# A change to a kernel

A Trainium2 kernel in Tile for eight cores. Each change is traced through the code before it is run; then its result is given, and at the end why.

## The inputs

From the reference program:

~~~python
kernel_name = 'mk_xattn_ffn_d1_seqx_r8_1ece05'
~~~

The reference program's inputs, by name, type and shape, before any split over the cores:

~~~text
x: bfloat16 [16, 256, 128]
ctx_768: bfloat16 [16, 64, 96]
L0_xattn_Wq: bfloat16 [128, 128]
L0_xattn_bq: bfloat16 [128]
L0_xattn_Wk: bfloat16 [96, 128]
L0_xattn_bk: bfloat16 [128]
L0_xattn_Wv: bfloat16 [96, 128]
L0_xattn_bv: bfloat16 [128]
L0_xattn_Wo: bfloat16 [128, 128]
L0_xattn_bo: bfloat16 [128]
L0_ffn_gate_w: bfloat16 [64, 128]
L0_ffn_gate_bias: bfloat16 [64]
L0_ffn_eg_w: bfloat16 [64, 64, 128]
L0_ffn_eu_w: bfloat16 [64, 64, 128]
L0_ffn_ed_w: bfloat16 [64, 128, 64]
L0_ffn_sg_w: bfloat16 [128, 128]
L0_ffn_su_w: bfloat16 [128, 128]
L0_ffn_sd_w: bfloat16 [128, 128]
~~~

## The kernel

This version passes the check below. Lines that stand in the diff are not repeated here, as marked.

~~~python
import contextlib
import ml_dtypes
import numpy as np
import concourse.bass as bass
from concourse import mybir
BF = mybir.dt.bfloat16
F32 = mybir.dt.float32
I32 = mybir.dt.int32
ACT = mybir.ActivationFunctionType
ALU = mybir.AluOpType
AX = mybir.AxisListType
ENG = mybir.EngineType
RG = [list(range(8))]
SHARD = ("core_a", "core_b", "hbm")
# ... lines 15 to 20 stand in the diff
    return {
        "x": (SHARD, None, None),
        "ctx_768": (SHARD, None, None),
        "L0_ffn_eg_w": (SHARD, None, None),
        "L0_ffn_eu_w": (SHARD, None, None),
        "L0_ffn_ed_w": (SHARD, None, None),
    }
C_ID, C_SEL, C_ONE, C_M4, C_IO, C_TL, C_TU, C_EC, C_H, C_END = 0, 128, 384, 448, 452, 516, 580, 644, 646, 662
def _consts():
    c = np.zeros((128, C_END), np.float32)
    c[:, C_ID : C_ID + 128] = np.eye(128)
    for r in range(4):
        for hh in range(4):
            pp, s2 = divmod(hh, 2)
            o = C_SEL + pp * 128 + s2 * 64
            c[32 * r + hh, o : o + 64] = -1.0
    for p in range(128):
        s2 = p // 64
        for pp in range(2):
            o = C_ONE + pp * 32 + pp * 16 + s2 * 8
            c[p, o : o + 8] = 1.0
        c[p, C_M4 + (p % 32) // 8] = 1.0
        c[p, C_H + p // 8] = 1.0
    c[:, C_IO : C_IO + 64] = np.arange(64)[None]
    e = np.arange(64)
    c[:64, C_TL : C_TL + 64] = e[None, :] < e[:, None]
    c[:64, C_TU : C_TU + 64] = e[:, None] < e[None, :]
    c[:64, C_EC] = 128 * e
    c[:, C_EC + 1] = 1.0
    return c.astype(ml_dtypes.bfloat16)
def bc(ap, dim, n):
    shape = list(ap.shape)
    shape[dim] = n
    return ap.broadcast_to(shape)
def kernel(tc, ins, outs):
    nc = tc.nc
    out = outs[0]
    const_d = nc.inline_tensor(_consts(), name="kconst")
    x, ctx = ins["x"], ins["ctx_768"]
    with tc.sbuf_pool(name="sb", bufs=1) as sb:
        nc.scalar.preload_act_table_set("natural_log_exp_and_others")
        xs = sb.tile([128, 2, 2, 128], BF, name="xs")
        gu_raw = sb.tile([128, 8, 128], BF, name="gu_raw")
        d_raw = sb.tile([128, 8, 64], BF, name="d_raw")
        ctx_s = sb.tile([128, 96], BF, name="ctx_s")
        cst = sb.tile([128, C_END], BF, name="cst")
        wq = sb.tile([128, 128], BF, name="wq")
        wk = sb.tile([96, 128], BF, name="wk")
        wv = sb.tile([96, 128], BF, name="wv")
        wo = sb.tile([128, 128], BF, name="wo")
        bqk = sb.tile([128, 2], BF, name="bqk")
        rows = sb.tile([1, 2, 128], BF, name="rows")
        sh_raw = sb.tile([128, 3, 128], BF, name="sh_raw")
        gw_raw = sb.tile([64, 128], BF, name="gw_raw")
        gb = sb.tile([128, 64], BF, name="gb")
        gbc = sb.tile([64, 1], BF, name="gbc")
        sp = nc.sync.dma_start
        sp(out=xs[:].rearrange("p b j h -> p b (j h)"), in_=x.rearrange("b (p j) h -> p b (j h)", j=2))
        sp(out=cst[:], in_=const_d[:, :])
        sp(out=ctx_s[:], in_=ctx.rearrange("b s c -> (b s) c"))
        sp(out=wk[:], in_=ins["L0_xattn_Wk"][:, :])
        sp(out=bqk[:, 1:2], in_=ins["L0_xattn_bk"].rearrange("(p o) -> p o", o=1))
        sp(out=wq[:], in_=ins["L0_xattn_Wq"][:, :])
        sp(out=bqk[:, 0:1], in_=ins["L0_xattn_bq"].rearrange("(p o) -> p o", o=1))
        sp(out=gu_raw[0:64], in_=ins["L0_ffn_eg_w"].rearrange("e i h -> i e h"))
        sp(out=gu_raw[64:128], in_=ins["L0_ffn_eu_w"].rearrange("e i h -> i e h"))
        sp(out=d_raw[:], in_=ins["L0_ffn_ed_w"].rearrange("e h i -> h e i"))
        sp(out=wv[:], in_=ins["L0_xattn_Wv"][:, :])
        sp(out=rows[:, 0], in_=ins["L0_xattn_bv"].rearrange("(o p) -> o p", o=1))
        sp(out=rows[:, 1], in_=ins["L0_xattn_bo"].rearrange("(o p) -> o p", o=1))
        sp(out=wo[:], in_=ins["L0_xattn_Wo"][:, :])
        sp(out=gw_raw[:], in_=ins["L0_ffn_gate_w"][:, :])
        for i, n in enumerate(("sg", "su", "sd")):
            sp(out=sh_raw[:, i], in_=ins[f"L0_ffn_{n}_w"][:, :])
# ... lines 95 to 102 stand in the diff
        nc.vector.memset(vbd[:], 0.0)
# ... lines 104 to 125 stand in the diff
        rank = sb.tile([64, 1], F32, name="rank")
        agu = all_gu[:].rearrange("p r f -> p (r f)")
        ad = all_d[:].rearrange("p r f -> p (r f)")
        def gather_gu(w, off, j, s2):
            return nc.gpsimd.tensor_copy(w[:, j, :, s2], agu[:, bass.ds(off, 128)].rearrange("p (g i) -> p g i", g=2))
# ... lines 131 to 137 stand in the diff
                return px.tile(shape, dt, name=name, tag=tag, bufs=1)
            V, A, T = nc.vector, nc.scalar, nc.tensor
            x2 = px.tile([128, 4, 128], F32, name="x2")
            x2f = x2[:].rearrange("p t h -> p (t h)")
# ... lines 142 to 172 stand in the diff
                    T.transpose(xT_ps[:, 128 * j : 128 * j + 128], xn[:, 2 * b + j], ident)
                V.tensor_copy(xT[:, half(b)], xT_ps[:])
                q_ps = ring([128, 256], F32, "q_ps")
                T.matmul(q_ps[:], wq[:], xT[:, half(b)], start=True, stop=True)
                A.activation(qT[:, half(b)], q_ps[:], ACT.Identity, bias=bqk[:, 0:1])
                V.tensor_tensor(kbd[:, b], bc(kT[:, b].unsqueeze(1), 1, 4), bc(cst[:, C_M4 : C_M4 + 4].unsqueeze(2), 2, 64), ALU.mult)
            pT = sb.tile([128, 2, 4, 2, 256], BF, name="pT")
            def scores_T(b, r, m=None):
                rr = slice(32 * r, 32 * r + 32)
                e_ps = ring([128, 2, 256], F32, "e_ps")
                for pp in range(2):
                    T.matmul(e_ps[:, pp], kbd[rr, b, 2 * pp : 2 * pp + 2].rearrange("p h k -> p (h k)"), qT[rr, half(b)], start=True, stop=m is None, tile_position=(32 * r, 0))
                    if m is not None:
                        T.matmul(e_ps[:, pp], cst[rr, C_SEL + 128 * pp : C_SEL + 128 * pp + 128], m[rr, half(b)], start=False, stop=True, tile_position=(32 * r, 0))
                A.activation(pT[:, b, r], e_ps[:], ACT.Exp, scale=SCALE)
            for r in range(4):
                scores_T(0, r)
            gbf = sb.tile([64, 1], F32, name="gbf")
            r_gt = sb.tile([64, 64], F32, name="r_gt")
            r_eq = sb.tile([64, 64], F32, name="r_eq")
            prm = sb.tile([64, 64], BF, name="prm")
            ix_i = sb.tile([1, 64], I32, name="ix_i")
            rk = sb.tile([64, 1], F32, name="rk")
            qk_m = sb.tile([128, 2], F32, name="qk_m")
# ... lines 197 to 274 stand in the diff
                mT = sb.tile([128, 512], BF, name="mT")
                V.memset(m_sb[:], 0.0)
                for b in range(2):
                    for r in range(4):
                        rr = slice(32 * r, 32 * r + 32)
                        s_ps = ring([128, 2, 256], F32, "s_ps")
                        for j in range(2):
                            t = 2 * b + j
                            T.matmul(s_ps[:, j], qT[rr, 128 * t : 128 * t + 128], kbd[rr, b].rearrange("p h k -> p (h k)"), start=True, stop=True, tile_position=(32 * r, 0))
                        V.tensor_reduce(m_sb[:, 2 * b : 2 * b + 2, r, 0:4], s_ps[:].rearrange("p j (h k) -> p j h k", h=4), AX.X, ALU.max)
                    mT_ps = one("r", [128, 256], BF, "mT_ps")
                    for j in range(2):
                        T.transpose(mT_ps[:, 128 * j : 128 * j + 128], m_sb[:, 2 * b + j].rearrange("p r c -> p (r c)"), ident)
# ... lines 288 to 309 stand in the diff
            g8 = sb.tile([128, 4, 8], F32, name="g8")
            gk = sb.tile([128, 4, 8], F32, name="gk")
            ms = sb.tile([128, 4, 64], F32, name="ms")
            t8 = sb.tile([128, 4, 8], F32, name="t8")
            ssum = sb.tile([128, 4], F32, name="ssum")
            rsum = sb.tile([128, 4], F32, name="rsum")
# ... lines 316 to 322 stand in the diff
                x2T[b] = ring([128, 256], BF, "x2T_ps")
                for j in range(2):
                    T.transpose(x2T[b][:, 128 * j : 128 * j + 128], xn2[:, 2 * b + j], ident)
            def logits(b):
                V.tensor_copy(x2h[:, half(b)], x2T[b][:])
                lg = one("c" if b == 0 else "moe", [128, 2, 64], F32, "lg")
# ... lines 329 to 341 stand in the diff
                for t in (2 * b, 2 * b + 1):
                    V.max(g8[:, t], gm[:, t])
            def r_gk(b):
                V.tensor_tensor(gk[:, bt(b)], gm[:, bt(b)], bc(g8[:, bt(b), 3:4], 2, 8), ALU.is_ge)
            def r_ms(b):
                V.tensor_tensor(ms[:, bt(b)].rearrange("p t (g e) -> p (t g) e", g=8), sc[:, bt(b)].rearrange("p t (g e) -> p (t g) e", g=8), bc(gk[:, bt(b)].rearrange("p t g -> p (t g)").unsqueeze(2), 2, 8), ALU.mult)
            def r_t8(b):
                for t in (2 * b, 2 * b + 1):
                    V.max(t8[:, t], ms[:, t])
            def r_sum(b):
                V.tensor_reduce(ssum[:, bt(b)], t8[:, bt(b), 0:6], AX.X, ALU.add)
            def r_sel(b):
                for t in (2 * b, 2 * b + 1):
                    V.scalar_tensor_tensor(sel[:, t], ms[:, t], t8[:, t, 5:6], ms[:, t], ALU.is_ge, ALU.mult)
            def r_eps(b):
                V.tensor_scalar(ssum[:, bt(b)], ssum[:, bt(b)], 1e-8, None, ALU.add)
            def r_rec(b):
                V.reciprocal(rsum[:, bt(b)], ssum[:, bt(b)])
            def r_comb(b):
                for t in (2 * b, 2 * b + 1):
                    A.activation(comb[:, t], sel[:, t], ACT.Copy, scale=rsum[:, t : t + 1])
            def r_combT(b):
                cbT_ps = one("r", [64, 256], BF, "cbT_ps")
# ... lines 365 to 414 stand in the diff
            r_gm(1)
# ... lines 416 to 421 stand in the diff
            r_sum(0)
            r_sel(0)
# ... lines 424 to 450 stand in the diff
                    for t in range(4):
                        T.matmul(lt[:, 0:1], comb[:, t], cst[:, C_EC + 1 : C_EC + 2], start=(t == 0), stop=(t == 3))
                    V.scalar_tensor_tensor(act_f[:], lt[:, 0:1], 0.0, rk[:], ALU.is_gt, ALU.mult)
                    V.tensor_copy(act_b[:], act_f[:])
                if j == 1:
# ... lines 456 to 510 stand in the diff
                    late_pair(k)
                    if k + 1 < NLATE:
                        with nc.If(n > 2 * (k + 1)):
                            late(k + 1)
                        for eng in (nc.gpsimd, nc.tensor, nc.scalar, nc.vector, nc.sync):
# ... lines 516 to 530 stand in the diff
                cc.remote_dma_broadcast_einops(allres[:], res[:], remote_sem=cc.sems[0], repeat="R p f -> S p R f")
                cc.wait_inc(cc.sems[0], 16, acquire=[allres[:]])
            nc.sync.dma_start(
                out=out.rearrange("(r b) (p j) h -> p r b (j h)", b=2, j=2),
                in_=allres[:].rearrange("p r (b f) -> p r b f", b=2))
~~~

## The check

Each version is built for the chip and then run in the instruction-level simulator with its race detector on. The run must end, and the outputs must be finite and agree with the reference within bounds. A version can fail by a data race, a semaphore race, a deadlock, NaN or inf, wrong values, a read of memory that it has not written, or a refusal by the build. The simulator fills memory that was never written with NaN and refuses most reads of bytes that still belong to an earlier tile. Tile gives a tile its slot at its first write; tiles of one tag take their slots in the order in which the code first writes them, while other ready work may be reordered; a deadlock over slots is found when the kernel is built.

## Change 1, to the kernel above

~~~diff
--- before.py
+++ after.py
@@ -15,6 +15,8 @@
 SCALE = 1.0 / float(np.sqrt(8.0))
 NFIX = 8
 NLATE = 32 - NFIX
+NPRE = 4
+NPOOL = 2
 LIMIT = 60.0
 SAFE = "the value is a sum of one-hot products with a table of valid offsets"
 def input_shard_spec():
@@ -95,8 +97,6 @@
         nc.gpsimd.dma_start(out=gb[:], in_=bc(ins["L0_ffn_gate_bias"].rearrange("(o e) -> o e", o=1), 0, 128))
         nc.gpsimd.dma_start(out=gbc[:], in_=ins["L0_ffn_gate_bias"].rearrange("(p o) -> p o", o=1))
         ident = cst[:, C_ID : C_ID + 128]
-        eps = sb.tile([128, 1], F32, name="eps")
-        nc.vector.memset(eps[:], 1e-5)
         ones1 = sb.tile([1, 128], BF, name="ones1")
         nc.vector.memset(ones1[:], 1.0)
         vbd = sb.tile([128, 2, 8, 32], BF, name="vbd")
@@ -104,22 +104,21 @@
         combT = sb.tile([128, 512], BF, name="combT")
         nc.vector.memset(combT[64:128], 0.0)
         ex = sb.tile([128, NFIX, 2, 64], BF, name="ex")
-        nc.gpsimd.memset(ex[64:128], 0.0)
-        exl = sb.tile([128, NLATE, 2, 64], BF, name="exl")
-        nc.gpsimd.memset(exl[64:128], 0.0)
+        nc.vector.memset(ex[64:128], 0.0)
+        prm2 = sb.tile([128, 48], BF, name="prm2")
+        nc.vector.memset(prm2[64:128], 0.0)
         biasp = sb.tile([128, 64], F32, name="biasp")
         my_gu = sb.tile([128, 1024], BF, name="my_gu")
         my_d = sb.tile([128, 1024], BF, name="my_d")
         all_gu = sb.tile([128, 8, 1024], BF, name="all_gu")
         all_d = sb.tile([128, 8, 1024], BF, name="all_d")
         w_gu = sb.tile([128, NFIX, 2, 2, 64], BF, name="w_gu")
+        w_gul = sb.tile([128, NLATE, 2, 2, 64], BF, name="w_gul")
         w_d = sb.tile([128, NFIX, 128], BF, name="w_d")
-        w_gul = sb.tile([128, NLATE, 2, 2, 64], BF, name="w_gul")
         w_dl = sb.tile([128, NLATE, 128], BF, name="w_dl")
         shT = sb.tile([128, 448], BF, name="shT")
         x2h = sb.tile([128, 512], BF, name="x2h")
         res = sb.tile([128, 512], BF, name="res")
-        moe_h = sb.tile([128, 512], BF, name="moe_h")
         allres = sb.tile([128, 8, 512], BF, name="allres")
         cnt_i = sb.tile([1, 2], I32, name="cnt_i")
         late_i = sb.tile([1, 48], I32, name="late_i")
@@ -131,7 +130,7 @@
         def gather_d(w, off, j, s2):
             ps = slice(64 * s2, 64 * s2 + 64)
             return nc.gpsimd.tensor_copy(w[ps, j], ad[ps, bass.ds(off, 128)])
-        with tc.psum_pool(name="px", bufs=1) as px, tc.sbuf_pool(name="sm", bufs=1) as sm, tc.manual_schedule(engines={ENG.PE, ENG.Activation, ENG.DVE, ENG.SP}):
+        with tc.psum_pool(name="px", bufs=1) as px, tc.sbuf_pool(name="sm", bufs=1) as sm, tc.manual_schedule(engines={ENG.PE, ENG.Activation, ENG.DVE, ENG.SP, ENG.Pool}):
             def ring(shape, dt, name):
                 return px.tile(shape, dt, name=name, tag="s", bufs=4)
             def one(tag, shape, dt, name):
@@ -142,31 +141,36 @@
             def half(b):
                 return slice(256 * b, 256 * b + 256)
             def ln_tiles(n, name):
-                return [sb.tile([128, n] + sfx, F32, name=k + name) for k, sfx in (("st", [6]), ("mv", [2]), ("rs", []))]
+                return [sb.tile([128, n] + sfx, F32, name=k + name) for k, sfx in (("st", [6]), ("mv", [2]), ("rs", []), ("nb", []))]
             def rstd(rs, mv):
-                A.activation(rs[:], mv[:, :, 1], ACT.Ln, bias=eps[:])
-                A.activation(rs[:], rs[:], ACT.Exp, scale=-0.5)
+                nc.gpsimd.tensor_scalar(rs[:], mv[:, :, 1], 1e-5, -0.5, ALU.add, ALU.pow)
+            def shift(nb, rs, mv):
+                V.scalar_tensor_tensor(nb[:], mv[:, :, 0], -1.0, rs[:], ALU.mult, ALU.mult)
             T.matmul(x2f, ident, xs[:].rearrange("p b j h -> p (b j h)"), start=True, stop=True, skip_group_check=True)
-            st1, mv1, rs1 = ln_tiles(4, "a")
-            for t in range(4):
-                V.bn_stats(st1[:, t], xs[:, t // 2, t % 2])
-            for t in range(4):
-                V.bn_aggr(mv1[:, t], st1[:, t])
-            rstd(rs1, mv1)
-            cT_ps = one("r", [96, 128], BF, "cT_ps")
-            T.transpose(cT_ps[:], ctx_s[:], ident)
-            cT = sb.tile([96, 2, 2, 64], BF, name="cT")
-            V.tensor_copy(cT[:], bc(cT_ps[:].rearrange("c (b s) -> c b s", b=2).unsqueeze(2), 2, 2))
-            k_ps = one("c", [128, 2, 64], F32, "k_ps")
-            T.matmul(k_ps[:], wk[:], cT[:, :, 0], start=True, stop=True)
-            kT = sb.tile([128, 2, 64], BF, name="kT")
-            A.activation(kT[:], k_ps[:], ACT.Identity, bias=bqk[:, 1:2])
+            ln1 = [ln_tiles(2, f"a{b}") for b in range(2)]
             xn = sb.tile([128, 4, 128], BF, name="xn")
             xT = sb.tile([128, 512], BF, name="xT")
             qT = sb.tile([128, 512], BF, name="qT")
             kbd = sb.tile([128, 2, 4, 64], BF, name="kbd")
-            for t in range(4):
-                V.tensor_scalar(xn[:, t], xs[:, t // 2, t % 2], mv1[:, t, 0:1], rs1[:, t : t + 1], ALU.subtract, ALU.mult)
+            for b in range(2):
+                st, mv, rs, nb = ln1[b]
+                for j in range(2):
+                    V.bn_stats(st[:, j], xs[:, b, j])
+                for j in range(2):
+                    V.bn_aggr(mv[:, j], st[:, j])
+                rstd(rs, mv)
+                shift(nb, rs, mv)
+                if b == 0:
+                    cT_ps = one("r", [96, 128], BF, "cT_ps")
+                    T.transpose(cT_ps[:], ctx_s[:], ident)
+                    cT = sb.tile([96, 2, 2, 64], BF, name="cT")
+                    V.tensor_copy(cT[:], bc(cT_ps[:].rearrange("c (b s) -> c b s", b=2).unsqueeze(2), 2, 2))
+                    k_ps = one("c", [128, 2, 64], F32, "k_ps")
+                    T.matmul(k_ps[:], wk[:], cT[:, :, 0], start=True, stop=True)
+                V.tensor_scalar(xn[:, 2 * b], xs[:, b, 0], mv[:, 0, 0:1], rs[:, 0:1], ALU.subtract, ALU.mult)
+                A.activation(xn[:, 2 * b + 1], xs[:, b, 1], ACT.Identity, bias=nb[:, 1:2], scale=rs[:, 1:2])
+            kT = sb.tile([128, 2, 64], BF, name="kT")
+            A.activation(kT[:], k_ps[:], ACT.Identity, bias=bqk[:, 1:2])
             for b in range(2):
                 xT_ps = ring([128, 256], BF, "xT_ps")
                 for j in range(2):
@@ -197,78 +201,43 @@
             qk_b = sb.tile([128, 1], BF, name="qk_b")
             bnd = sb.tile([1, 1], F32, name="bnd")
             bnd_i = sb.tile([1, 1], I32, name="bnd_i")
-            tp = one("c", [128, 8, 128], BF, "tp")
+            tp = one("moe", [128, 8, 128], BF, "tp")
             for e in range(8):
                 T.transpose(tp[:, e], gu_raw[:, e], ident)
             V.tensor_reduce(qk_m[:, 1:2], kT[:].rearrange("p b s -> p (b s)"), AX.X, ALU.max, apply_absolute_value=True)
-            V.tensor_copy(gbf[:], gbc[:])
             V.tensor_reduce(qk_m[:, 0:1], qT[:], AX.X, ALU.max, apply_absolute_value=True)
-            V.tensor_scalar(r_gt[:], gb[0:64], gbf[:], None, ALU.is_gt)
-            V.scalar_tensor_tensor(r_eq[:], gb[0:64], gbf[:], cst[0:64, C_TL : C_TL + 64], ALU.is_equal, ALU.mult)
             V.tensor_tensor(qk_b[:], qk_m[:, 0:1], qk_m[:, 1:2], ALU.mult)
-            V.tensor_tensor(r_eq[:], r_eq[:], r_gt[:], ALU.add)
             V.tensor_copy(my_gu[:], tp[:].rearrange("p e f -> p (e f)"))
-            V.tensor_reduce(rank[:], r_eq[:], AX.X, ALU.add)
             bd_ps = one("r", [1, 16], F32, "bd_ps")
             T.matmul(bd_ps[:], qk_b[:], cst[:, C_H : C_H + 16], start=True, stop=True)
-            V.tensor_reduce(bnd[:], bd_ps[:], AX.X, ALU.max)
-            V.tensor_scalar(prm[:], cst[0:64, C_IO : C_IO + 64], rank[:], None, ALU.is_equal)
-            V.tensor_scalar(bnd_i[:], bnd[:], LIMIT / SCALE, None, ALU.is_gt)
             for r in range(2):
                 scores_T(1, r)
-            ix_ps = one("r", [1, 64], F32, "ix_ps")
-            T.matmul(ix_ps[:], cst[0:64, C_EC : C_EC + 1], prm[:], start=True, stop=True)
-            V.tensor_copy(ix_i[:], ix_ps[:])
+            v_ps = one("c", [128, 2, 128], F32, "v_ps")
             for b in range(2):
-                v_ps = one("c" if b else "r", [128, 128], F32, "v_ps")
-                T.matmul(v_ps[:], cT[:, b].rearrange("c u s -> c (u s)"), wv[:], start=True, stop=False)
-                T.matmul(v_ps[:], ones1[:], rows[:, 0], start=False, stop=True)
-                vv = v_ps[:].rearrange("k (r q d) -> k r q d", r=4, q=4)
+                T.matmul(v_ps[:, b], cT[:, b].rearrange("c u s -> c (u s)"), wv[:], start=True, stop=False)
+                T.matmul(v_ps[:, b], ones1[:], rows[:, 0], start=False, stop=True)
+            V.tensor_reduce(bnd[:], bd_ps[:], AX.X, ALU.max)
+            V.tensor_scalar(bnd_i[:], bnd[:], LIMIT / SCALE, None, ALU.is_gt)
+            for r in range(2, 4):
+                scores_T(1, r)
+            tp2 = one("r", [128, 8, 128], BF, "tp2")
+            for e in range(8):
+                for s2 in range(2):
+                    T.transpose(tp2[64 * s2 : 64 * s2 + 64, e], d_raw[:, e], ident)
+            for b in range(2):
+                vv = v_ps[:, b].rearrange("k (r q d) -> k r q d", r=4, q=4)
                 vb = vbd[:, b].rearrange("k p c -> k (p c)").rearrange("k (r z) -> k r z", r=4)
                 for s2 in range(2):
                     ps = slice(64 * s2, 64 * s2 + 64)
                     for pp in range(2):
                         o = pp * 48 + s2 * 8
                         V.tensor_copy(vb[ps, :, o : o + 8], vv[ps, :, 2 * pp + s2])
-            tp2 = one("moe", [128, 8, 128], BF, "tp2")
-            for e in range(8):
-                for s2 in range(2):
-                    T.transpose(tp2[64 * s2 : 64 * s2 + 64, e], d_raw[:, e], ident)
             V.tensor_copy(my_d[:], tp2[:].rearrange("p e f -> p (e f)"))
-            for r in range(2, 4):
-                scores_T(1, r)
-            nc.gpsimd.tensor_copy(ex[0:64], bc(prm[:, 0 : 2 * NFIX].rearrange("p (j s) -> p j s", s=2).unsqueeze(3), 3, 64))
             with tc.collective(replica_groups=RG, shared_outs=[all_gu[:], all_d[:]], sems=2) as cc:
                 cc.remote_dma_broadcast_einops(all_gu[:], my_gu[:], remote_sem=cc.sems[0], repeat="R p f -> S p R f")
                 cc.remote_dma_broadcast_einops(all_d[:], my_d[:], remote_sem=cc.sems[1], repeat="R p f -> S p R f")
                 cc.wait_inc(cc.sems[0], 16, acquire=[all_gu[:]])
                 cc.wait_inc(cc.sems[1], 16, acquire=[all_d[:]])
-            at = sb.tile([128, 512], BF, name="at")
-            rd = sb.tile([128, 512], F32, name="rd")
-            xn2 = sb.tile([128, 4, 128], BF, name="xn2")
-            ln2 = [ln_tiles(2, f"b{b}") for b in range(2)]
-            def attend(b):
-                od_ps = one("c" if b == 0 else "moe", [128, 2, 256], F32, "od_ps")
-                for pp in range(2):
-                    for r in range(4):
-                        T.matmul(od_ps[32 * r : 32 * r + 32, 1], cst[:, C_ONE + 32 * pp : C_ONE + 32 * pp + 32], pT[:, b, r, pp], start=(pp == 0), stop=(pp == 1), tile_position=(0, 32 * r))
-                for pp in range(2):
-                    for r in range(4):
-                        T.matmul(od_ps[32 * r : 32 * r + 32, 0], vbd[:, b, 2 * r + pp], pT[:, b, r, pp], start=(pp == 0), stop=(pp == 1), tile_position=(0, 32 * r))
-                A.activation(rd[:, half(b)], od_ps[:, 1], ACT.Ln)
-                A.activation(rd[:, half(b)], rd[:, half(b)], ACT.Exp, scale=-1.0)
-                V.tensor_tensor(at[:, half(b)], od_ps[:, 0], rd[:, half(b)], ALU.mult)
-            attend(0)
-            sT_ps = one("r", [128, 448], BF, "sT_ps")
-            for i in range(3):
-                T.transpose(sT_ps[:, 128 * i : 128 * i + 128], sh_raw[:, i], ident)
-            T.transpose(sT_ps[:, 384:448], gw_raw[:], cst[0:64, 0:64])
-            for t in range(4):
-                T.matmul(x2[:, t], ones1[:], rows[:, 1], start=False, stop=True, skip_group_check=True)
-            attend(1)
-            V.tensor_copy(shT[:], sT_ps[:])
-            V.tensor_copy(biasp[:], gb[:])
-            V.tensor_scalar(rk[:], rank[:], float(2 * NFIX), None, ALU.is_ge)
             _, (big,) = nc.values_load_multi_w_load_instructions(bnd_i[0:1, 0:1], min_val=0, max_val=1, skip_runtime_bounds_check_because=SAFE)
             with tc.If(big > 0):
                 m_sb = sb.tile([128, 4, 4, 32], BF, name="m_sb")
@@ -288,22 +257,63 @@
                     A.copy(mT[:, half(b)], mT_ps[:])
                     for r in range(4):
                         scores_T(b, r, mT)
-                    attend(b)
-            for b in range(2):
-                st, mv, rs = ln2[b]
-                for j in range(2):
-                    t = 2 * b + j
+            at = sb.tile([128, 512], BF, name="at")
+            rd = sb.tile([128, 512], F32, name="rd")
+            xn2 = sb.tile([128, 4, 128], BF, name="xn2")
+            ln2 = [ln_tiles(2, f"b{b}") for b in range(2)]
+            hold = {}
+            def attend(b):
+                od_ps = one("c" if b == 0 else "moe", [128, 2, 256], F32, "od_ps")
+                for pp in range(2):
+                    for r in range(4):
+                        T.matmul(od_ps[32 * r : 32 * r + 32, 1], cst[:, C_ONE + 32 * pp : C_ONE + 32 * pp + 32], pT[:, b, r, pp], start=(pp == 0), stop=(pp == 1), tile_position=(0, 32 * r))
+                for pp in range(2):
+                    for r in range(4):
+                        T.matmul(od_ps[32 * r : 32 * r + 32, 0], vbd[:, b, 2 * r + pp], pT[:, b, r, pp], start=(pp == 0), stop=(pp == 1), tile_position=(0, 32 * r))
+                A.activation(rd[:, half(b)], od_ps[:, 1], ACT.Ln)
+                hold["last"] = A.activation(rd[:, half(b)], rd[:, half(b)], ACT.Exp, scale=-1.0)
+                V.tensor_tensor(at[:, half(b)], od_ps[:, 0], rd[:, half(b)], ALU.mult)
+            def x2_add(b):
+                for t in (2 * b, 2 * b + 1):
                     T.matmul(x2[:, t], at[:, 128 * t : 128 * t + 128], wo[:], start=False, stop=True, skip_group_check=True)
-            for b in range(2):
-                st, mv, rs = ln2[b]
+            def ln2_stats(b):
+                st, mv, rs, nb = ln2[b]
                 for j in range(2):
                     V.bn_stats(st[:, j], x2[:, 2 * b + j])
                 for j in range(2):
                     V.bn_aggr(mv[:, j], st[:, j])
                 rstd(rs, mv)
+                shift(nb, rs, mv)
             def xn2_op(b, j):
-                _, mv, rs = ln2[b]
-                V.tensor_scalar(xn2[:, 2 * b + j], x2[:, 2 * b + j], mv[:, j, 0:1], rs[:, j : j + 1], ALU.subtract, ALU.mult)
+                _, mv, rs, nb = ln2[b]
+                A.activation(xn2[:, 2 * b + j], x2[:, 2 * b + j], ACT.Identity, bias=nb[:, j : j + 1], scale=rs[:, j : j + 1])
+            for t in range(4):
+                T.matmul(x2[:, t], ones1[:], rows[:, 1], start=False, stop=True, skip_group_check=True)
+            attend(0)
+            V.tensor_copy(gbf[:], gbc[:])
+            V.tensor_scalar(r_gt[:], gb[0:64], gbf[:], None, ALU.is_gt)
+            V.scalar_tensor_tensor(r_eq[:], gb[0:64], gbf[:], cst[0:64, C_TL : C_TL + 64], ALU.is_equal, ALU.mult)
+            V.tensor_tensor(r_eq[:], r_eq[:], r_gt[:], ALU.add)
+            V.tensor_reduce(rank[:], r_eq[:], AX.X, ALU.add)
+            V.tensor_scalar(prm[:], cst[0:64, C_IO : C_IO + 64], rank[:], None, ALU.is_equal)
+            nc.gpsimd.tensor_copy(ex[0:64], bc(prm[:, 0 : 2 * NFIX].rearrange("p (j s) -> p j s", s=2).unsqueeze(3), 3, 64))
+            attend(1)
+            with tc.issue_after(hold["last"].ins):
+                A.preload_act_table_set("silu_and_others")
+            sT_ps = one("r", [128, 448], BF, "sT_ps")
+            for i in range(3):
+                T.transpose(sT_ps[:, 128 * i : 128 * i + 128], sh_raw[:, i], ident)
+            T.transpose(sT_ps[:, 384:448], gw_raw[:], cst[0:64, C_ID : C_ID + 64])
+            x2_add(0)
+            x2_add(1)
+            V.tensor_copy(shT[:], sT_ps[:])
+            ix_ps = one("r", [1, 64], F32, "ix_ps")
+            T.matmul(ix_ps[:], cst[0:64, C_EC : C_EC + 1], prm[:], start=True, stop=True)
+            ln2_stats(0)
+            V.tensor_scalar(biasp[:], gb[:], 0.5, None, ALU.add)
+            ln2_stats(1)
+            V.tensor_copy(ix_i[:], ix_ps[:])
+            V.tensor_scalar(rk[:], rank[:], float(2 * NFIX), None, ALU.is_ge)
             th = sb.tile([128, 4, 64], F32, name="th")
             sc = sb.tile([128, 4, 64], F32, name="sc")
             gm = sb.tile([128, 4, 8], F32, name="gm")
@@ -316,7 +326,6 @@
             sel = sb.tile([128, 4, 64], F32, name="sel")
             comb = sb.tile([128, 4, 64], BF, name="comb")
             x2T = [None, None]
-            hold = {}
             def bt(b):
                 return slice(2 * b, 2 * b + 2)
             def to_h(b):
@@ -329,13 +338,9 @@
                 for j in range(2):
                     t = 2 * b + j
                     T.matmul(lg[:, j], x2h[:, 128 * t : 128 * t + 128], shT[:, 384:448], start=True, stop=True)
-                A.activation(th[:, bt(b)], lg[:], ACT.Exp, scale=-1.0)
-            def sig(b):
-                V.tensor_scalar(th[:, bt(b)], th[:, bt(b)], 1e30, 1.0, ALU.min, ALU.add)
-                A.activation(th[:, bt(b)], th[:, bt(b)], ACT.Ln)
-                hold["last"] = A.activation(th[:, bt(b)], th[:, bt(b)], ACT.Exp, scale=-1.0)
+                A.activation(th[:, bt(b)], lg[:], ACT.Tanh, scale=0.5)
             def r_sc(b):
-                V.tensor_tensor(sc[:, bt(b)], th[:, bt(b)], bc(biasp[:].unsqueeze(1), 1, 2), ALU.add)
+                V.scalar_tensor_tensor(sc[:, bt(b)], th[:, bt(b)], 0.5, bc(biasp[:].unsqueeze(1), 1, 2), ALU.mult, ALU.add)
             def r_gm(b):
                 V.tensor_reduce(gm[:, bt(b)], sc[:, bt(b)].rearrange("p t (g e) -> p t g e", g=8), AX.X, ALU.max)
             def r_g8(b):
@@ -365,50 +370,60 @@
                 for j in range(2):
                     T.transpose(cbT_ps[:, 128 * j : 128 * j + 128], comb[:, 2 * b + j], ident)
                 A.copy(combT[0:64, half(b)], cbT_ps[:])
-            s_sb = [sm.tile([128, 512], BF, name=f"s_sb{i}") for i in range(2)]
+            s_sb = [sm.tile([128, 512], BF, name=f"s_sb{i}") for i in range(NPRE + 2)]
+            u_sb = [sm.tile([128, 512], BF, name=f"u_sb{i}") for i in range(NPRE + 1)]
+            su_sb = [sm.tile([128, 512], BF, name=f"su_sb{i}") for i in range(NPRE)]
             c_sb = [sm.tile([128, 512], BF, name=f"c_sb{i}") for i in range(2)]
             sc_sb = [sm.tile([128, 512], BF, name=f"sc_sb{i}") for i in range(2)]
             h_sb = sm.tile([128, 2, 512], BF, name="h_sb")
+            h_sh = sm.tile([128, 512], BF, name="h_sh")
             g_t, u_t = {}, {}
             def wgu(w, j, g):
                 return w[:, j, g].rearrange("p s i -> p (s i)")
-            def wex(w, j):
-                return w[:, j].rearrange("p s f -> p (s f)")
+            def s_of(j):
+                return s_sb[NPRE if j < 0 else j if j < NPRE else j % 2 + NPRE][:]
             def gu_mm(j):
                 g_t[j], u_t[j] = ring([128, 512], F32, "g_ps"), ring([128, 512], F32, "u_ps")
-                T.matmul(g_t[j][:], shT[:, 0:128] if j < 0 else wgu(w_gu, j, 0), x2h[:], start=True, stop=True)
-                T.matmul(u_t[j][:], shT[:, 128:256] if j < 0 else wgu(w_gu, j, 1), x2h[:], start=True, stop=True)
+                for g, o in enumerate((g_t[j], u_t[j])):
+                    T.matmul(o[:], shT[:, 128 * g : 128 * g + 128] if j < 0 else wgu(w_gu, j, g), x2h[:], start=True, stop=True)
             def silu(j):
-                A.activation(s_sb[j % 2][:], g_t[j][:], ACT.Silu)
+                A.activation(s_of(j), g_t[j][:], ACT.Silu)
+            def pre(j):
+                gu_mm(j)
+                silu(j)
+                A.copy(u_sb[j if j >= 0 else NPRE][:], u_t[j][:])
+                if j < 0:
+                    nc.gpsimd.tensor_tensor(h_sh[:], u_sb[NPRE][:], s_of(j), ALU.mult)
+                elif j < NPOOL:
+                    nc.gpsimd.tensor_tensor(su_sb[j][:], u_sb[j][:], s_of(j), ALU.mult)
             def cmb(j):
-                cp = one("c", [128, 512], F32, "c_ps")
-                T.matmul(cp[:], wex(ex, j), combT[:], start=True, stop=True)
-                A.copy(c_sb[j % 2][:], cp[:])
-                V.tensor_tensor(sc_sb[j % 2][:], s_sb[j % 2][:], c_sb[j % 2][:], ALU.mult)
-            def hid(j):
-                V.tensor_tensor(h_sb[:, j % 2], u_t[j][:], (s_sb if j < 0 else sc_sb)[j % 2][:], ALU.mult)
+                cp = one("moe" if j % 2 else "c", [128, 512], F32, "c_ps")
+                T.matmul(cp[:], ex[:, j].rearrange("p s f -> p (s f)"), combT[:], start=True, stop=True)
+                if j < NPRE:
+                    if j >= NPOOL:
+                        V.tensor_tensor(su_sb[j][:], u_sb[j][:], s_of(j), ALU.mult)
+                    V.tensor_tensor(h_sb[:, j % 2], cp[:], su_sb[j][:], ALU.mult)
+                else:
+                    A.copy(c_sb[j % 2][:], cp[:])
+                    V.tensor_tensor(sc_sb[j % 2][:], s_of(j), c_sb[j % 2][:], ALU.mult)
+                    V.tensor_tensor(h_sb[:, j % 2], u_t[j][:], sc_sb[j % 2][:], ALU.mult)
             def down(j):
-                T.matmul(hold["moe"][:], shT[:, 256:384] if j < 0 else w_d[:, j], h_sb[:, j % 2], start=(j < 0), stop=True, skip_group_check=True)
+                for t in range(4):
+                    h = (h_sh[:] if j < 0 else h_sb[:, j % 2])[:, 128 * t : 128 * t + 128]
+                    T.matmul(x2[:, t], h, shT[:, 256:384] if j < 0 else w_d[:, j], start=False, stop=True, skip_group_check=True)
+            _, offs_po = nc.values_load_multi_w_load_instructions(ix_i[0:1, 0 : 2 * NFIX], engines=[ENG.Pool], min_val=0, max_val=63 * 128, skip_runtime_bounds_check_because=SAFE)
             for s in range(2 * NFIX):
-                if s == 0:
-                    _, offs = nc.values_load_multi_w_load_instructions(ix_i[0:1, 0 : 2 * NFIX], engines=[ENG.Pool], min_val=0, max_val=63 * 128, skip_runtime_bounds_check_because=SAFE)
-                gather_gu(w_gu, offs[s], s // 2, s % 2)
-            for s in range(2 * NFIX):
-                gather_d(w_d, offs[s], s // 2, s % 2)
+                gather_gu(w_gu, offs_po[s], s // 2, s % 2)
             xn2_op(0, 0)
             xn2_op(0, 1)
             to_h(0)
             xn2_op(1, 0)
+            xn2_op(1, 1)
             logits(0)
-            xn2_op(1, 1)
             to_h(1)
-            sig(0)
             logits(1)
-            gu_mm(-1)
             r_sc(0)
-            sig(1)
-            with tc.issue_after(hold["last"].ins):
-                A.preload_act_table_set("silu_and_others")
+            pre(-1)
             r_gm(0)
             r_sc(1)
             r_g8(0)
@@ -416,6 +431,7 @@
             r_gk(0)
             r_g8(1)
             r_ms(0)
+            pre(0)
             r_gk(1)
             r_t8(0)
             r_ms(1)
@@ -424,27 +440,25 @@
             r_eps(0)
             r_t8(1)
             r_rec(0)
-            silu(-1)
+            pre(1)
+            for s in range(2 * NFIX):
+                gather_d(w_d, offs_po[s], s // 2, s % 2)
+            pre(2)
             r_comb(0)
             r_sum(1)
             r_sel(1)
             r_eps(1)
             r_rec(1)
             r_combT(0)
-            hid(-1)
-            gu_mm(0)
+            pre(3)
             r_comb(1)
-            hold["moe"] = one("moe", [128, 512], F32, "moe")
             r_combT(1)
-            silu(0)
             lt = one("r", [64, 64], F32, "lt")
             act_f = sb.tile([64, 1], F32, name="act_f")
             act_b = sb.tile([64, 1], BF, name="act_b")
             pos = sb.tile([64, 1], F32, name="pos")
-            prm2 = sb.tile([64, 48], BF, name="prm2")
             for j in range(NFIX):
-                cmb(j)
-                if j + 1 < NFIX:
+                if j + 1 >= NPRE and j + 1 < NFIX:
                     gu_mm(j + 1)
                     silu(j + 1)
                 if j == 0:
@@ -456,55 +470,59 @@
                     lp = one("r", [64, 64], F32, "lp")
                     T.matmul(lp[:, 0:1], cst[0:64, C_TU : C_TU + 64], act_b[:], start=True, stop=True)
                     V.tensor_copy(pos[:], lp[:, 0:1])
-                    V.tensor_scalar(prm2[:], cst[0:64, C_IO : C_IO + 48], pos[:], act_f[:], ALU.is_equal, ALU.mult)
+                    V.tensor_scalar(prm2[0:64], cst[0:64, C_IO : C_IO + 48], pos[:], act_f[:], ALU.is_equal, ALU.mult)
                 if j == 2:
                     li = one("r", [1, 64], F32, "li")
-                    T.matmul(li[:, 0:48], cst[0:64, C_EC : C_EC + 1], prm2[:], start=True, stop=True)
+                    T.matmul(li[:, 0:48], cst[0:64, C_EC : C_EC + 1], prm2[0:64], start=True, stop=True)
                     T.matmul(li[:, 48:49], act_b[:], cst[0:64, C_EC + 1 : C_EC + 2], start=True, stop=True)
                     V.tensor_scalar(cnt_i[:, 0:1], li[:, 48:49], 1.0, None, ALU.max)
                     V.tensor_copy(late_i[:], li[:, 0:48])
-                hid(j)
+                cmb(j)
                 down(j - 1)
-            down(NFIX - 1)
-            moe = hold["moe"]
-            gp, up = [None] * 2, [None] * 2
+            gp, up, cp = [None] * 2, [None] * 2, [None] * 2
             for i in range(2):
-                gp[(NFIX + i) % 2], up[(NFIX + i) % 2] = ring([128, 512], F32, "g_l"), ring([128, 512], F32, "u_l")
-            cp = one("c", [128, 512], F32, "c_l")
+                gp[i], up[i] = ring([128, 512], F32, "g_l"), ring([128, 512], F32, "u_l")
+                cp[i] = one("moe" if i else "c", [128, 512], F32, "c_l")
+            sl = s_sb[NPRE:]
             s_w, s_pe, s_a, s_v, s_done = (tc.alloc_semaphore(n) for n in ("s_w", "s_pe", "s_a", "s_v", "s_done"))
-            fin = [t[:] for t in (w_gul, w_dl, exl, x2h, combT, all_gu, all_d, prm2, moe, h_sb, cnt_i, late_i, *gp, *up, cp, *s_sb, *c_sb, *sc_sb)]
+            fin = [t[:] for t in (w_dl, w_gul, w_d, x2h, combT, all_gu, all_d, prm2, x2, h_sb, cnt_i, late_i, *gp, *up, *cp, *sl, *c_sb, *sc_sb)]
             with tc.tile_critical(name="late", done={(s_done, 1): fin}):
                 _, (n,) = nc.values_load_multi_w_load_instructions(cnt_i[0:1, 0:1], min_val=1, max_val=48, skip_runtime_bounds_check_because=SAFE)
                 regs = {}
                 def late_pair(k):
-                    b = (NFIX + k) % 2
+                    b = k % 2
                     if k % 8 == 0:
                         _, v = nc.values_load_multi_w_load_instructions(late_i[0:1, 2 * k : 2 * k + 16], engines=[ENG.Pool], min_val=0, max_val=63 * 128, skip_runtime_bounds_check_because=SAFE)
                         regs.update({2 * k + i: v[i] for i in range(16)})
-                    nc.gpsimd.tensor_copy(exl[0:64, k], bc(prm2[:, 2 * k : 2 * k + 2].unsqueeze(2), 2, 64))
-                    gather_d(w_dl, regs[2 * k], k, 0)
                     gather_gu(w_gul, regs[2 * k], k, 0)
                     gather_gu(w_gul, regs[2 * k + 1], k, 1).then_inc(s_w, 1)
-                    nc.gpsimd.wait_ge(s_w, 2 * k + 1)
+                    gather_d(w_dl, regs[2 * k], k, 0).then_inc(s_w, 1)
+                    nc.gpsimd.wait_ge(s_w, 3 * k + 2)
                     gather_d(w_dl, regs[2 * k + 1], k, 1).then_inc(s_w, 1)
-                    nc.gpsimd.wait_ge(s_w, 2 * k + 2)
-                    nc.tensor.wait_ge(s_w, 2 * k + 2)
+                    nc.gpsimd.wait_ge(s_w, 3 * k + 3)
+                    nc.tensor.wait_ge(s_w, 3 * k + 1)
                     if k >= 2:
                         nc.tensor.wait_ge(s_v, 2 * k - 2)
-                    nc.tensor.matmul(gp[b][:], wgu(w_gul, k, 0), x2h[:], start=True, stop=True).then_inc(s_pe, 1)
-                    nc.tensor.matmul(up[b][:], wgu(w_gul, k, 1), x2h[:], start=True, stop=True).then_inc(s_pe, 1)
+                    for g, o in enumerate((gp[b], up[b])):
+                        nc.tensor.matmul(o[:], wgu(w_gul, k, g), x2h[:], start=True, stop=True).then_inc(s_pe, 1)
+                    if k >= 2:
+                        nc.tensor.wait_ge(s_a, 2 * k - 2)
+                    for s2 in range(2):
+                        m = nc.tensor.matmul(cp[b][64 * s2 : 64 * s2 + 64], bc(prm2[:, 2 * k + s2 : 2 * k + s2 + 1], 1, 64), combT[:], start=True, stop=True, tile_position=(0, 64 * s2))
+                    m.then_inc(s_pe, 1)
                     if k:
-                        nc.tensor.wait_ge(s_a, 2 * k)
-                    nc.tensor.matmul(cp[:], wex(exl, k), combT[:], start=True, stop=True).then_inc(s_pe, 1)
-                    if k:
+                        nc.tensor.wait_ge(s_w, 3 * k)
                         nc.tensor.wait_ge(s_v, 2 * k)
-                        nc.tensor.matmul(moe[:], w_dl[:, k - 1], h_sb[:, 1 - b], start=False, stop=True, skip_group_check=True)
+                        for t in range(4):
+                            nc.tensor.matmul(x2[:, t], h_sb[:, 1 - b, 128 * t : 128 * t + 128], w_dl[:, k - 1], start=False, stop=True, skip_group_check=True)
+                    else:
+                        down(NFIX - 1)
                     nc.scalar.wait_ge(s_pe, 3 * k + 1)
-                    nc.scalar.activation(s_sb[b][:], gp[b][:], ACT.Silu).then_inc(s_a, 1)
+                    nc.scalar.activation(sl[b][:], gp[b][:], ACT.Silu).then_inc(s_a, 1)
                     nc.scalar.wait_ge(s_pe, 3 * k + 3)
-                    nc.scalar.copy(c_sb[b][:], cp[:]).then_inc(s_a, 1)
+                    nc.scalar.copy(c_sb[b][:], cp[b][:]).then_inc(s_a, 1)
                     nc.vector.wait_ge(s_a, 2 * k + 2)
-                    nc.vector.tensor_tensor(sc_sb[b][:], s_sb[b][:], c_sb[b][:], ALU.mult).then_inc(s_v, 1)
+                    nc.vector.tensor_tensor(sc_sb[b][:], sl[b][:], c_sb[b][:], ALU.mult).then_inc(s_v, 1)
                     nc.vector.wait_ge(s_v, 2 * k + 1)
                     nc.vector.tensor_tensor(h_sb[:, b], up[b][:], sc_sb[b][:], ALU.mult).then_inc(s_v, 1)
                 def late(k):
@@ -516,15 +534,14 @@
                             eng.nop(nofuse=True)
                 late(0)
                 last = nc.tensor.snap((n + 1) // 2 - 1, min_val=0, max_val=NLATE - 1)
+                nc.tensor.wait_ge(s_w, last * 3 + 3)
                 nc.tensor.wait_ge(s_v, last * 2 + 2)
-                nc.tensor.matmul(
-                    moe[:], w_dl[:].rearrange("p j f -> p (j f)")[:, bass.ds(last * 128, 128)],
-                    h_sb[:].rearrange("p k f -> p (k f)")[:, bass.ds((last % 2) * 512, 512)],
-                    start=False, stop=True, skip_group_check=True).then_inc(s_done, 1)
-            for b in range(2):
-                (nc.vector.tensor_copy if b == 0 else nc.scalar.copy)(moe_h[:, half(b)], moe[:, half(b)])
-            for t in range(4):
-                nc.tensor.matmul(x2[:, t], moe_h[:, 128 * t : 128 * t + 128], ident, start=False, stop=True, skip_group_check=True)
+                for t in range(4):
+                    m = nc.tensor.matmul(
+                        x2[:, t], h_sb[:].rearrange("p k f -> p (k f)")[:, 128 * t : 640 + 128 * t][:, bass.ds((last % 2) * 512, 128)],
+                        w_dl[:].rearrange("p j f -> p (j f)")[:, bass.ds(last * 128, 128)],
+                        start=False, stop=True, skip_group_check=True)
+                m.then_inc(s_done, 1)
             nc.vector.tensor_copy(res[:, 0:256], x2f[:, 0:256])
             nc.scalar.copy(res[:, 256:512], x2f[:, 256:512])
             with tc.collective(replica_groups=RG, shared_outs=[allres[:]], sems=1) as cc:
~~~

### Trace

**Step 1. The hunks in order.**
- Constants: NPRE=4 and NPOOL=2. `eps` is dropped.
- `exl`, `moe_h`, `hold["moe"]` go. `prm2` becomes [128,48] with rows 64–127 zeroed by VectorE.
- `manual_schedule` gains `ENG.Pool`.
- LN: `rstd` moves to GpSimd (add, pow); new `nb` feeds an ACTIVATE normalise.
- PSUM tags: `tp` to "moe", `tp2` to "r", one `v_ps` [128,2,128] in "c".
- The `big` block now precedes both `attend` calls; the rank chain and `ex` copy follow `attend(0)`.
- Router: Tanh in place of Exp/Ln/Exp, `biasp` gains 0.5.
- Experts: `pre(j)` copies u to SBUF; `cmb` alternates "c"/"moe"; `down` accumulates into `x2`.
- Late: `s_w` counts three per pair, two `cp` banks, broadcast `prm2` stationary, `down(NFIX - 1)` inside the critical section.

**Step 2. Removed names.** Does anything still use `eps`, `exl`, `wex`, `hid`, `sig` or `moe`? Their printed uses are all in removed lines; `fin` lists `x2`, `w_d` and `*cp` instead. `hold = {}` now stands before `attend`, which writes `hold["last"]`, and `issue_after` reads it after `attend(1)`. The names hold.

**Step 3. LN operands.** `nc.gpsimd.tensor_scalar(rs[:], mv[:, :, 1], 1e-5, -0.5, ALU.add, ALU.pow)` touches only SBUF, so the GpSimd ban on PSUM in the Trainium skill's PSUM page is respected. The result is (var+eps)^-0.5. `nb` = -mean*rs, so ACTIVATE gives x*rs - mean*rs, agreeing with the VectorE subtract/multiply form. Scale and bias are [128,1] fp32 pointers. The Trainium skill does not say whether pow exists on GpSimd; this stays a small build risk.

**Step 4. PSUM slots.** x2 takes one bank, "s" four, "r", "c", "moe" one each: eight of 2 KiB. `tp` and `tp2` are 8*128*2 = 2048 bytes.
Tag "r": cT_ps, bd_ps, tp2, mT_ps twice, sT_ps, ix_ps, cbT_ps twice, lt, lp, li. TensorE's `tp2` waits for the `bnd` reduce, which VectorE reaches after `my_gu`, needing only `tp`. `ix_ps` waits for the `shT` copy, which VectorE issues before `ln2_stats(0)`. No reader stands behind its own successor.
Tag "c": k_ps, v_ps, od_ps(0), lg(0), even c_ps, then the first c_l. `v_ps` waits for ScalarE's `kT`, which precedes all scores. `attend(0)` waits for the `vbd` copies, which it needs anyway.
Tag "moe": tp, od_ps(1), lg(1), odd c_ps, then the second c_l. These are linear too.

**Step 5. Ring "s".** With x2T(0), x2T(1) in slots 0 and 1, j=-1 takes 2,3; j=0 takes 0,1; j=3 takes 2,3; j=4 takes 0,1; j=7 takes 2,3. For j<NPRE both tiles are released by ScalarE (silu and copy), with no wait on routing. `gu_mm(6)` is issued in iteration 5 and needs two free slots; `silu(4)` and `silu(5)`, both written before it, free those of `g_t[4]` and `g_t[5]`. For 7 they are those of `u_t[4]` and `g_t[6]`, read by `cmb(4)` and `silu(6)` before it. `g_l`,`u_l` then take the four slots after `cmb(7)`.

**Step 6. In-order Pool.** Its order is rstd twice, collective work, `ex` copy, rstd twice, offsets, 16 gu gathers, `h_sh`, `su_sb[0]`, `su_sb[1]`, 16 d gathers. Can it block VectorE for ever? ln2 on VectorE waits for Pool, which may wait for remote weights; every core's broadcast reads only `my_gu`/`my_d`, earlier. `h_sh` needs u and s of j=-1, which do not need Pool gathers. `su_sb[0]` needs `w_gu`, gathered earlier on Pool. `down(0)` needs `w_d`, gathered later but not waiting on any down. It is acyclic.

**Step 7. SBUF indexing.** `s_of`: -1→4, 0..3→same, 4→4, 5→5, 6→4, 7→5; six tiles. Slot 4 is read by Pool before silu(4), an order Tile tracks. `u_sb` has five entries, -1→4. `h_sb[:, j % 2]`: `cmb(j+2)` comes after `down(j)` in issue, again tracked.

**Step 8. Values.** The router gives 0.5*tanh(z/2)+0.5+bias, which is sigmoid plus bias. `down` computes h^T w: stationary [128,128 tokens], moving `w_d[:, j]` [128,128], output [tokens, hidden], exactly `x2[:, t]`. Its bits were set by the first x2 matmul with start=True over 512 columns, and nothing else shares that bank, so start=False adds. VectorE and ScalarE read x2 for ln2 and xn2 before the downs, since g depends on x2h. `v_ps` halves share a bank; the b=1 start clears bits after group 0 has finished, so nothing is lost.

**Step 9. The `big` block.** It rewrites `pT` before both `attend` calls, so a single attend uses the final scores, with m subtracted in numerator and denominator alike. `mT_ps` takes "r" after `my_d` has read `tp2`.

**Step 10. Late semaphores.** `s_w` goes 1,2,3 for k=0; 4,5,6 for k=1; 70,71,72 for k=23. TensorE waits `3 * k + 1`: second gu gather. Could the unwaited `gather_d` increment meet it first? The TensorE page calls GpSimd strict FIFO per Q7, and completion joins all cores, idle ones included; so the increments come in order, and the first gu gather is covered as well. `w_dl[:, k-1]` waits 3k = 3(k-1)+3. The tail waits last*3+3.
`s_pe` is three per pair: gp, up, second cp half. cp[b] reuse at k=2 waits s_a>=2 (copy of k=0); gp/up wait s_v>=2. k=23: s_a>=44, s_v>=44, both belonging to k=21.

**Step 11. `down(7)` in the section.** It reads `h_sb[:, 1]` in pair 0. VectorE first rewrites that at k=1 after s_a>=4, hence s_pe>=6, an increment on matmuls issued after `down(7)`; the TensorE page says matmuls complete in program order. If n<=2, the tail follows it on TensorE and reads `h_sb[:, 0]`. `w_d` and `h_sb` are in `fin`. For k≥2, h_sb[b] is likewise read in step k-1, before s_pe=3k+3.

**Step 12. Broadcast stationary.** `bc(prm2[:, c:c+1], 1, 64)` is [128,64], zero step in a free dim; outputs are partitions 0–63 and 64–127 with matching column positions (0,0) and (0,64). The highest column is 47. Rows 64–127 of both `prm2` and `combT` are zeroed, so no NaN enters. The two starts clear separate quadrants.

**Step 13. Tail slice.** The window is 128t..640+128t; offset 512 plus 128 reaches 640, and t=3 ends at 1024. In bounds.

**Step 14. Weighing.** No fault was found. The residual risk is the builder: pow on GpSimd, Tanh with the preloaded set, or a zero-step stationary. The riskiest new access is the rewrite of `h_sb[:, 1]` against `down(NFIX - 1)`, closed by `nc.scalar.wait_ge(s_pe, 3 * k + 3)` ahead of the copy VectorE waits for. The forecast is a pass.

Verdict before the run: it passes the check (chance of passing: 77 in 100).

### Result

The version was refused by the build.

~~~text
AssertionError: tensor_scalar on nc.gpsimd: op0=add and op1=pow must each be one of bypass, add, subtract, mult, max, min, is_equal, is_gt, is_ge, is_le, is_lt, the Pool engine's TENSOR_SCALAR op set (neuron-cc: NCC_IXCG966 "Instruction engine check failed (Pool)"; a bit-vector op pair is a Vector-engine-only form there, NCC_IBIR766). not_equal and the bit-vector ops run on nc.vector.tensor_scalar; divide, pow, mod and abs_max on neither engine's tensor_scalar
~~~

## Trying a fix

Step 3 left `pow` on Pool as a build risk; the message makes it the fault. The changed `rstd` line calls `nc.gpsimd.tensor_scalar` with `ALU.add` as op0 and `ALU.pow` as op1. Pool's set has add but no pow, and the message rules pow and divide out of VectorE's `tensor_scalar` too, so renaming the engine cures nothing. Both layer norms use this `rstd`; no other printed call uses pow. A repair must supply (var + 1e-5)^-0.5 from accepted operations. ScalarE's Ln then Exp did so before, with `eps` as bias. Restoring only that pair has a consequence: `ln2_stats` comes after the preload of `silu_and_others`, so its Ln and Exp would follow the switch. The preload therefore belongs after `ln2_stats(1)`, behind its last Exp.

~~~diff
--- before.py
+++ after.py
@@ -98,4 +98,6 @@
         nc.gpsimd.dma_start(out=gbc[:], in_=ins["L0_ffn_gate_bias"].rearrange("(p o) -> p o", o=1))
         ident = cst[:, C_ID : C_ID + 128]
+        eps = sb.tile([128, 1], F32, name="eps")
+        nc.vector.memset(eps[:], 1e-5)
         ones1 = sb.tile([1, 128], BF, name="ones1")
         nc.vector.memset(ones1[:], 1.0)
@@ -144,5 +146,6 @@
                 return [sb.tile([128, n] + sfx, F32, name=k + name) for k, sfx in (("st", [6]), ("mv", [2]), ("rs", []), ("nb", []))]
             def rstd(rs, mv):
-                nc.gpsimd.tensor_scalar(rs[:], mv[:, :, 1], 1e-5, -0.5, ALU.add, ALU.pow)
+                A.activation(rs[:], mv[:, :, 1], ACT.Ln, bias=eps[:])
+                return A.activation(rs[:], rs[:], ACT.Exp, scale=-0.5)
             def shift(nb, rs, mv):
                 V.scalar_tensor_tensor(nb[:], mv[:, :, 0], -1.0, rs[:], ALU.mult, ALU.mult)
@@ -283,5 +286,5 @@
                 for j in range(2):
                     V.bn_aggr(mv[:, j], st[:, j])
-                rstd(rs, mv)
+                hold["last"] = rstd(rs, mv)
                 shift(nb, rs, mv)
             def xn2_op(b, j):
@@ -299,6 +302,4 @@
             nc.gpsimd.tensor_copy(ex[0:64], bc(prm[:, 0 : 2 * NFIX].rearrange("p (j s) -> p j s", s=2).unsqueeze(3), 3, 64))
             attend(1)
-            with tc.issue_after(hold["last"].ins):
-                A.preload_act_table_set("silu_and_others")
             sT_ps = one("r", [128, 448], BF, "sT_ps")
             for i in range(3):
@@ -313,4 +314,6 @@
             V.tensor_scalar(biasp[:], gb[:], 0.5, None, ALU.add)
             ln2_stats(1)
+            with tc.issue_after(hold["last"].ins):
+                A.preload_act_table_set("silu_and_others")
             V.tensor_copy(ix_i[:], ix_ps[:])
             V.tensor_scalar(rk[:], rank[:], float(2 * NFIX), None, ALU.is_ge)
~~~

Ln and Exp replace the refused operation, and the table switch now follows the last of them and precedes Tanh and Silu. VectorE's `shift` waits on ScalarE, which waits on earlier `bn_aggr` results and the `eps` memset, so no cycle arises; `eps` costs 32 bytes per partition. The build stopped early, so later novelties are untested: Tanh in the silu set, the broadcast stationary, and the unseparated `s_w` increments on Pool. They weigh more than the patch. Chance of passing: 60 in 100.

The patched version was refused by the build.

~~~text
ValueError: add_manual_dep: a NoSync edge I-511 (traced at kernel.py:317) -> I-509 (traced at kernel.py:149) (reason: issue_after) is not allowed inside a manual_schedule() region
~~~

### A second try, on top of the first

The pow refusal is gone, and another fault that it hid now shows. The message rejects a NoSync edge, reason issue_after, from I-511, the preload at line 317, to I-509, the Exp that `rstd` traces at line 149. The wrapper `with tc.issue_after(hold["last"].ins):` makes that edge. The kernel before the change passed with such a wrapper, while Pool was outside `manual_schedule`; the added `ENG.Pool` is therefore the likely trigger, as it makes all five engines manual. The change's own wrapper after `attend(1)` stood in the same region. A repair that leaves Pool manual should keep the switch behind the last Exp without this edge. ScalarE is manually scheduled, so the written order should already supply that. Dropping the wrapper keeps Pool manual; no other printed `issue_after` remains.

~~~diff
--- before.py
+++ after.py
@@ -314,6 +314,5 @@
             V.tensor_scalar(biasp[:], gb[:], 0.5, None, ALU.add)
             ln2_stats(1)
-            with tc.issue_after(hold["last"].ins):
-                A.preload_act_table_set("silu_and_others")
+            A.preload_act_table_set("silu_and_others")
             V.tensor_copy(ix_i[:], ix_ps[:])
             V.tensor_scalar(rk[:], rank[:], float(2 * NFIX), None, ALU.is_ge)
~~~

Without the wrapper that NoSync edge is not recorded, and the preload stays after `ln2_stats(1)` and before `xn2_op` in ScalarE's written order. The patch adds no tile and no wait. The remaining risk lies in untested parts: Tanh from the silu set, the zero-step stationary, and the late section, where TensorE counts `s_w` while Pool raises it again without an intervening wait. Those keep the forecast moderate. Chance of passing: 60 in 100.

The patched version passed the check.

The run confirms that the build takes the Ln and Exp pair and the preload without its wrapper; nothing was run on a chip. It does not show that `ENG.Pool` set off the second refusal. The patch cures both faults for the check, but gives up `rstd` on Pool and the preload's place before the `ln2` statistics. The writes to `hold["last"]` now serve nothing and could go.

## Why change 1 failed

Two rules of the build decide the case, both printed only in its messages. The Pool engine's `tensor_scalar` takes operations from its own set, and the power is outside it. Before the change the same value came from Ln and Exp on ScalarE, with `eps` as bias, so no such operation was asked for.

The second message refuses the NoSync edge that `issue_after` records inside this `manual_schedule()` region. The first refusal hid it, because the build stopped at `rstd`. The kernel before the change wrapped its preload in the same way, inside a region that named four engines, and passed, so the rule does not forbid such an edge in every region, whatever the message's wording suggests. The added `ENG.Pool` is the printed difference in that region's arguments and the likely trigger, though no run took it out alone. With ScalarE under manual scheduling, the written place of the preload supplies the order that the wrapper asked for.

On a chip. The build refuses this version, so no program exists and nothing reaches a chip.

The trace in hindsight. Step 3 went wrong. It quoted the deciding line, checked memory and algebra, and left the operation as "a small build risk". That the operands lie in SBUF was allowed to stand for the operation being legal on the engine. Step 14 then repeated "pow on GpSimd" as residual risk beside a forecast of a pass.

The printed code pointed at the spot: the removed `rstd` reached the same value through ScalarE Ln and Exp, and no printed line of the earlier kernel uses `ALU.pow`. Neither proves a refusal; the list of allowed operations is first printed in the message. The "small" size given to the risk had no support.

The trace missed the second refusal as well. Step 2 asked of `issue_after` only whether `hold["last"]` exists when it is read, and Step 6 took the added Pool engine as a question of waits. Neither asked whether the wrapper may still stand in the region. Its rule could not be read from the printed code, but the pairing of an enlarged region with a wrapper inside it deserved a place among the risks of Step 14.

Step 6 is also wrong to say that Pool, when VectorE's ln2 waits for it, "may wait for remote weights": `cc.wait_inc` as called here holds no engine itself, though this core's later accesses to `all_gu` and `all_d` wait for its count, and both ln2 `rstd` calls stand before the first gather. Step 5 says that for j<NPRE ScalarE releases the ring tiles "with no wait on routing". For j=3 that is false: `pre(3)` is written after `r_comb(0)` and `r_combT(0)`, whose ScalarE instructions need the routing result. No cycle follows, since those need nothing of j=3. Neither slip bears on a refusal.

To carry over. When a change moves arithmetic to a `tensor_scalar` on `nc.gpsimd`, check each of its two operations against the Pool engine's own set: `pow` is outside it, however sound the operands' memory and the algebra are, and VectorE's `tensor_scalar` refuses it as well. When a change adds an engine to `manual_schedule`, check that each `issue_after` inside is still allowed.
